# A change to a kernel

A Trainium2 kernel in raw Bass. Each change is traced through the code before it is run; then its result is given, and at the end why.

## The inputs

From the reference program:

~~~python
kernel_name = 'mk_macaron_d1_jaxref_r4_4d23a0'
_drawn_inputs = setup_inputs
def setup_inputs(seed: int=0):
    np.random.seed(seed)
    _w = jnp.asarray
    def _L0_attn_setup():
        import jax, jax.numpy as jnp
        import numpy as np
        EPS = 1e-08
        key = jax.random.key(seed)
        k0, k1, k2, k3 = jax.random.split(key, 4)
        B, S, D = (8, 512, 256)
        scale = 1.0 / np.sqrt(D)
        x = jax.random.normal(k0, (B, S, D), dtype=jnp.float32)
        Wq = jax.random.normal(k1, (D, D), dtype=jnp.float32) * scale
        Wk = jax.random.normal(k2, (D, D), dtype=jnp.float32) * scale
        Wv = jax.random.normal(k3, (D, D), dtype=jnp.float32) * scale
        return {'x': x, 'Wq': Wq, 'Wk': Wk, 'Wv': Wv}
    _L0_attn_in = _L0_attn_setup()
    def _L0_ffn_setup():
        import jax, jax.numpy as jnp
        import numpy as np
        D_MODEL = 256
        H_SHARED = 512
        H_ROUTED = 256
        N_EXPERTS = 8
        TOP_K = 2
        key = jax.random.key(seed)
        ks = jax.random.split(key, 8)
        B, T = (2, 512)
        sc_d = 1.0 / np.sqrt(D_MODEL)
        sc_hs = 1.0 / np.sqrt(H_SHARED)
        sc_hr = 1.0 / np.sqrt(H_ROUTED)
        return {'x': jax.random.normal(ks[0], (B, T, D_MODEL), dtype=jnp.float32), 'router_w': jax.random.normal(ks[1], (N_EXPERTS, D_MODEL), dtype=jnp.float32) * sc_d, 'router_bias': jnp.zeros((N_EXPERTS,), dtype=jnp.float32), 'sw1': jax.random.normal(ks[2], (D_MODEL, H_SHARED), dtype=jnp.float32) * sc_d, 'sw3': jax.random.normal(ks[3], (D_MODEL, H_SHARED), dtype=jnp.float32) * sc_d, 'sw2': jax.random.normal(ks[4], (H_SHARED, D_MODEL), dtype=jnp.float32) * sc_hs, 'ew1': jax.random.normal(ks[5], (N_EXPERTS, D_MODEL, H_ROUTED), dtype=jnp.float32) * sc_d, 'ew2': jax.random.normal(ks[6], (N_EXPERTS, H_ROUTED, D_MODEL), dtype=jnp.float32) * sc_hr}
    _L0_ffn_in = _L0_ffn_setup()
    _d = {'L0_attn_x': _L0_attn_in['x'], 'L0_attn_Wq': _L0_attn_in['Wq'], 'L0_attn_Wk': _L0_attn_in['Wk'], 'L0_attn_Wv': _L0_attn_in['Wv'], 'L0_ffn_router_w': _L0_ffn_in['router_w'], 'L0_ffn_router_bias': _L0_ffn_in['router_bias'], 'L0_ffn_sw1': _L0_ffn_in['sw1'], 'L0_ffn_sw3': _L0_ffn_in['sw3'], 'L0_ffn_sw2': _L0_ffn_in['sw2'], 'L0_ffn_ew1': _L0_ffn_in['ew1'], 'L0_ffn_ew2': _L0_ffn_in['ew2']}
    _x0 = _d['L0_attn_x']
    _d['L0_attn_x'] = jax.random.normal(jax.random.fold_in(jax.random.key(seed), 1), (8, 1024, 256), dtype=_x0.dtype)
    del _x0
    return _d
def setup_inputs(seed=0):
    import zlib
    import numpy as np
    out = dict(_drawn_inputs(seed))
    spreads = {'L0_ffn_router_bias': (0.0, 0.1)}
    factors = {}
    for name, (base, spread) in spreads.items():
        noise = np.random.default_rng([zlib.crc32(name.encode()), seed]).standard_normal(out[name].shape)
        drawn = base * np.exp(spread * noise) if base else spread * noise
        out[name] = jnp.asarray(drawn.astype(out[name].dtype))
    for name, factor in factors.items():
        out[name] = (out[name] * factor).astype(out[name].dtype)
    return out
~~~

## The kernel

This version passes the check below. Parts that the changes do not touch are left out, as marked.

~~~python
from contextlib import ExitStack
import numpy as np
import concourse.bass as bass
from concourse import mybir
F32 = mybir.dt.float32
F32R = mybir.dt.float32r
BF16 = mybir.dt.bfloat16
I32 = mybir.dt.int32
ALU = mybir.AluOpType
ACT = mybir.ActivationFunctionType
AX = mybir.AxisListType
P = 128
B, S, D = 8, 1024, 256
TOKENS = B * S
TILES = TOKENS // P
J = 4
CH = TILES // J
N = J * P
KD = D // P
FS = 512
M = FS // P
E, TOPK = 8, 2
HR = 256
BR = 2 * P
CAP = TOKENS + BR
# ... lines 26 to 39 stand in the diff
    c[:, C_ID:C_ID + P] = np.eye(P)
    c[:, C_TRI:C_TRI + P] = p[:, None] <= p[None, :]
    c[:, C_ONE:C_ONE + P] = 1.0
# ... lines 43 to 49 stand in the diff
    ang = 2.0 * np.pi * n * f / D
    fwd = np.zeros((D, D), np.float32)
    fwd[:, :NF] = np.cos(ang)
    fwd[:, NF:] = -np.sin(ang)
    fwd[:, NF] = 1.0 - 2.0 * (np.arange(D) % 2)
    w = np.full((NF, 1), 2.0 / D)
# ... lines 56 to 68 stand in the diff
    def link(self, ins):
        self.n += 1
        ins.then_inc(self.sem, 1)
    def settle(self):
        self.eng.wait_ge(self.sem, self.reg + self.n)
def run_steps(eng, step, lo, a, b, hi, unroll, tally=None, per_turn=0):
    for s in range(lo, a):
        step(s, s % unroll, s // unroll)
    n0 = tally.n if tally else 0
    with eng.Fori(0, (b - a) // unroll) as i:
        if tally:
            tally.reg = i * per_turn
        for u in range(unroll):
            step(i * unroll + (a + u), (a + u) % unroll, i + a // unroll)
    if tally:
        assert tally.n - n0 == per_turn, (tally.n - n0, per_turn)
        tally.reg = 0
        tally.n = n0 + per_turn * ((b - a) // unroll)
    for s in range(b, hi):
        step(s, s % unroll, s // unroll)
def inside(c, n):
    return not isinstance(c, int) or 0 <= c < n
def atleast(eng, sem, value):
    if not isinstance(value, int) or value > 0:
        eng.wait_ge(sem, value)
def build(nc, x, wq, wk, wv, rw, rb, sw1, sw3, sw2, ew1, ew2, c_main, c_fwd, c_inv, c_tok, c_fill, c_sign, out):
    ctx = ExitStack()
    with ctx:
        def sb(name, shape, dt):
            return ctx.enter_context(nc.sbuf_tensor(name, shape, dt))
        def sem(name):
            return ctx.enter_context(nc.semaphore(name))
        lists = nc.dram_tensor("lists", (E * CAP + SPARE, ROW), F32, kind="Internal").ap()
        results = nc.dram_tensor("results", (2 * TOKENS + 2 * SPARE, D), F32, kind="Internal").ap()
        X = sb("X", [P, TILES, D], F32)
# ... lines 104 to 110 stand in the diff
        table = sb("table", [1, 2 * PAIRS + E], I32)
        st = sb("st", [P, 2, J, 6], F32)
        mv = sb("mv", [P, 2, J, 2], F32)
        rstd = sb("rstd", [P, 2, J], F32)
        shift = sb("shift", [P, 2, J], F32)
        rstd_1 = sb("rstd_1", [P, TILES], F32)
        shift_a = sb("shift_a", [P, TILES], F32)
        plus_1 = sb("plus_1", [P, 2, J], F32)
# ... lines 119 to 126 left out
        ones_f = cst[:, C_ONE:C_ONE + P]
# ... lines 128 to 131 left out
        def place(phase, name, shape, dt, at=None):
            size = int(np.prod(shape[1:])) * (2 if dt == BF16 else 4)
            if at is None:
                at = cursor.get(phase, 0)
                cursor[phase] = (at + size + 31) // 32 * 32
            where[name] = at
            assert at + size <= region_size, (phase, name, at + size, region_size)
            return nc.alloc_sbuf_tensor_at(f"{phase}_{name}", shape, dt, offset=region_at + at)
        where = {}
        SW = {(w, h): place("a", f"sw{w}{h}", [P, 2 * FS], F32R) for w in (1, 3, 2) for h in "hl"}
        rows = place("a", "rows", [P, 2, J, ROW], F32)
        small = place("a", "small", [P, 14, J, E], F32)
        XT = {h: place("a", f"xt{h}", [P, 2, KD, N], F32R) for h in "hl"}
        gate_u = place("a", "gate_u", [P, 2, N], F32)
        sig_t = place("a", "sig_t", [E, N], F32)
        U = {h: place("a", f"u{h}", [P, M, N], F32R) for h in "hl"}
        tail_at = where["ul"] + 4 * M * N + 4 * 2 * J * (NF + 1) // 2
# ... lines 149 to 155 stand in the diff
        raw_sw.append({1: raw_sw[0][1], 3: raw_sw[0][3],
                       2: place("w", "raw_sw2_again", [P, 2 * FS], F32, where["rows"] + 2 * 4 * 2 * FS)})
        raw_rw = place("w", "raw_rw", [E, D], F32, where["small"])
        raw_rb = place("w", "raw_rb", [1, J, E], F32, where["small"] + 4 * D)
        raw_ew = {1: place("w", "raw_ew1", [P, E, KD, HR], F32, where["xth"]),
                  2: place("w", "raw_ew2", [P, E, KD, HR], F32, where["uh"])}
        XB = place("b", "xb", [P, 4, 2, ROW], F32, where["rows"])
        XBT = {h: place("b", f"xbt{h}", [P, 4, KD, 2, P], F32R, where["sw1h"] + n * 4 * 4 * KD * BR) for n, h in enumerate("hl")}
        YB = place("b", "yb", [P, 4, 2, D], F32, where["sw1h"] + 2 * 4 * 4 * KD * BR)
        W1 = {h: place("b", f"w1{h}", [P, 3, KD * HR], F32R, where["xth"] + n * 4 * 3 * KD * HR) for n, h in enumerate("hl")}
        HB = place("b", "hb", [P, 2, 2 * HR], F32, where["gate_u"])
        HT = {h: place("b", f"ht{h}", [P, 4, KD, BR], F32R, where[f"u{h}"]) for h in "hl"}
        goal = place("b", "goal", [P, 12, 2], I32, where["small"])
        at = [where["xth"] + (6 + i) * 4 * KD * HR for i in range(2)] + [where["sig_t"], where["ul"] + 4 * M * N]
        raw_w = [place("b", f"raw_w{i}", [P, KD, D], F32, at[i]) for i in range(3)]
        raw_fwd = place("b", "raw_fwd", [P, KD, D], F32, at[3])
# ... lines 172 to 178 stand in the diff
        PX = place("t", "px", [P, J, D], F32)
        FQ = place("t", "fq", [P, 2, J, D], F32)
        TA = place("t", "ta", [P, J, HM], F32)
        TB = place("t", "tb", [P, J, HM], F32)
# ... lines 183 to 189 stand in the diff
        s_passed = sem("passed")
        s_const, s_small, s_raw, s_raw_e = sem("const_in"), sem("small_ok"), sem("raw_in"), [sem("raw_e1"), sem("raw_e2")]
# ... lines 192 to 200 left out
        s_ops, s_xout, s_gated = sem("o_ps"), sem("x_out"), sem("gates_ok")
        s_scat = [sem("scattered0"), sem("scattered1")]
        s_ends, s_tcol, s_trow, s_table, s_tail = (sem("ends_ok"), sem("table_col"), sem("table_ps"), sem("table_ok"),
                                                   sem("tail_rows"))
        s_xb = [sem(f"xb_in{i}") for i in range(4)]
        s_bps, s_bh, s_bl, s_mm1, s_gelu = sem("xb_ps"), sem("xb_h"), sem("xb_l"), sem("h1_ps"), sem("gelu_ok")
        s_goal, s_w1h, s_w1l, s_hh, s_hl, s_yps, s_yok = sem("goal_ok"), sem("w1_h"), sem("w1_l"), sem("ht_h"), sem("ht_l"), sem("y_ps"), sem("y_ok")
        s_ysc = [sem(f"y_out{i}") for i in range(4)]
        s_yg, s_comb, s_txn, s_full, s_atp, s_ah, s_al = (sem("yg_in"), sem("combined"), sem("a_xn"), sem("shift_added"),
# ... lines 210 to 216 left out
        s_f = [sem(f"f_in{i}") for i in range(4)]
        s_fc, s_store = sem("f_combined"), sem("stored")
# ... lines 219 to 225 stand in the diff
        def _(sp):
            sp.dma_start(cst[:], c_main).then_inc(s_const, 16)
            sp.dma_start(tok[:], c_tok).then_inc(s_const, 16)
            def shared_weights(layer):
                for w, src in ((1, sw1), (3, sw3), (2, sw2)):
                    k = KD if w != 2 else M
                    sp.dma_start(raw_sw[layer][w][:].rearrange("p (k n) -> p k n", k=k),
                                 src.rearrange("(k p) n -> p k n", p=P)).then_inc(s_raw, 16)
            sp.dma_start(raw_rw[:], rw).then_inc(s_raw, 16)
            for j in range(J):
                sp.dma_start(raw_rb[:, j, :], rb.rearrange("(a e) -> a e", a=1)).then_inc(s_raw, 16)
            shared_weights(0)
# ... lines 238 to 244 stand in the diff
                sp.dma_start(X[:, bass.ds(c * J, J), :], x_d[:, bass.ds(c * J, J), :]).then_inc(s_x[par], 16)
            run_steps(sp, load_x, 0, 2, CH, CH, 2)
            def phase_b(layer):
                sp.wait_ge(s_ends, layer + 1)
                for e in range(E):
                    end = sp.value_load(table[0:1, 2 * PAIRS + e:2 * PAIRS + e + 1], min_val=e * CAP,
                                        max_val=e * CAP + TOKENS)
                    sp.dma_start(lists[bass.ds(end, BR), :], fill[e * BR:(e + 1) * BR, :]).then_inc(s_tail, 16)
                sp.wait_ge(s_spare, 16)
                sp.wait_ge(s_table, layer + 1)
                sp.wait_ge(s_tail, E * 16 * (layer + 1))
                for h in range(2):
# ... lines 257 to 267 stand in the diff
            phase_b(0)
            for i, src in enumerate((wk, wv, wq)):
                sp.dma_start(raw_w[i][:], src.rearrange("(k p) n -> p k n", p=P)).then_inc(s_mat, 16)
            sp.dma_start(raw_fwd[:], c_fwd.rearrange("(k p) n -> p k n", p=P)).then_inc(s_mat, 16)
# ... lines 272 to 279 stand in the diff
            sp.wait_ge(s_comb, CH)
# ... lines 281 to 293 stand in the diff
            ch = Tally(pool, s_pool)
            def rstd_of(q, count, chunk=None):
                pool.wait_ge(s_var, count)
                apart(pool)
                ch.link(pool.tensor_scalar(rstd[:, q, :], mv[:, q, :, 1], LN_EPS, 1.0, ALU.add, ALU.mult))
                ch.link(pool.tensor_tensor(shift[:, q, :], mv[:, q, :, 0], neg_one[:], ALU.mult))
# ... lines 300 to 302 left out
                if chunk is None:
                    pool.tensor_tensor(shift[:, q, :], shift[:, q, :], rstd[:, q, :], ALU.mult).then_inc(s_rstd, 1)
                else:
# ... lines 306 to 311 left out
                    pool.tensor_copy(shift_a[:, bass.ds(chunk * J, J)], shift[:, q, :]).then_inc(s_rstd, 1)
            def steps_a(layer):
                g0, v0 = CH * layer, 2 * CH * layer
                def step(s, par, half):
                    if inside(s + 3, CH):
                        rstd_of(1 - par, s + (v0 + 4))
                    if inside(s + 1, CH):
                        c, g, q = s + 1, s + (g0 + 1), 1 - par
                        pool.wait_ge(s_slot, g + 1)
# ... lines 321 to 328 stand in the diff
                                    pool.indirect_dma_start(
                                        out=lists,
                                        out_offset=bass.IndirectOffsetOnAxis(ap=slots[:, q, k, j:j + 1], axis=0),
                                        in_=rows[:, q, j, :], in_offset=None).then_inc(s_scat[h], 16)
                return step
            def phase_b(layer):
                def step(n, u, q):
                    pool.wait_ge(s_yok, n + (PAIRS * layer + 1))
                    apart(pool)
                    for blk in range(2):
                        pool.indirect_dma_start(
                            out=results,
                            out_offset=bass.IndirectOffsetOnAxis(ap=goal[:, u, blk:blk + 1], axis=0),
                            in_=YB[:, u % 4, blk, :], in_offset=None).then_inc(s_ysc[u % 4], 16)
# ... lines 343 to 346 left out
            def attention(s, par, half, meanwhile=None):
# ... lines 348 to 354 left out
                if prev:
                    pool.wait_ge(s_kvd, s)
                    atleast(pool, s_cps, s - 1)
                    if par == 1:
# ... lines 359 to 362 left out
                        pool.tensor_tensor(PX[:, 3, :], PX[:, 2, :], KV[:, 3, :], ALU.add).then_inc(s_px, 1)
                    else:
# ... lines 365 to 368 left out
                        pool.tensor_tensor(PX[:, 2, :], PX[:, 1, :], KV[:, 2, :], ALU.add).then_inc(s_px, 1)
# ... lines 370 to 376 left out
                if prev:
# ... lines 378 to 381 left out
                    pool.tensor_tensor(fq[:, :, hi], TB[:], TA[:], ALU.subtract).then_inc(s_pc, 1)
# ... lines 383 to 385 left out
                    pool.tensor_tensor(fq[:, :, hi], fq[:, :, hi], RB[:, J:, 1:NF], ALU.mult).then_inc(s_p, 1)
# ... lines 387 to 392 left out
        def _(act):
# ... lines 394 to 402 left out
            def steps_a(layer):
# ... lines 404 to 415 left out
                def step(s, par, half):
                    now, nxt, far = inside(s, CH), inside(s + 1, CH), inside(s + 2, CH)
                    if now:
                        high_u(s, 0)
                        high_u(s, 1)
                        sigmoid_gate(s, 2)
                    if nxt:
                        act.wait_ge(s_rt, s + (g0 + 2))
                        atleast(act, s_logit, s + (g0 + 1))
                        act.activation(sig_t[:], bank[0:E, 6, :], ACT.Sigmoid).then_inc(s_rsig, 1)
                    if now:
                        high_u(s, 2)
                        sigmoid_gate(s, 3)
                    if nxt:
                        act.wait_ge(s_logit, s + (g0 + 2))
                        atleast(act, s_gated, s + (g0 + 1))
                        copy(prob[:].rearrange("p j e -> p (j e)"), bank[:, 7, 0:J * E]).then_inc(s_prob, 1)
                    if far:
                        act.wait_ge(s_rstd, s + (v0 + 3))
                        for h in range(2):
                            atleast(act, s_scat[h], s * 64 + 64 * (g0 + 1) if now else 64 * g0)
                        for j in range(J):
                            ins = act.activation(rows[:, par, j, 0:D],
                                                 X[:, bass.ds((s + 2) * J + j, 1), :].rearrange("p a d -> p (a d)"),
                                                 ACT.Identity, bias=shift[:, par, j:j + 1], scale=rstd[:, par, j:j + 1])
                        ins.then_inc(s_xn, 1)
                    if now:
                        high_u(s, 3)
                    if nxt:
                        sigmoid_gate(s + 1, 0)
                        sigmoid_gate(s + 1, 1)
                    if far:
                        act.wait_ge(s_tps, s + (g0 + 3))
                        copy(XT["h"][:, par, :, :], bank[:, 0:2, :]).then_inc(s_xh, 1)
# ... lines 450 to 458 left out
            def phase_b(layer):
                p0 = PAIRS * layer
                def rows_high(s, u):
                    act.wait_ge(s_bps, s + (p0 + 3))
# ... lines 463 to 470 left out
                def step(s, u, q):
                    par = u % 2
                    if isinstance(s, int) and s < 0:
                        weight_high(s, u)
                        rows_high(s, u)
                    elif inside(s + 2, PAIRS):
                        rows_high(s, u)
                        weight_high(s, u)
                    if inside(s, PAIRS):
                        act.wait_ge(s_mm1, s + (p0 + 1))
                        atleast(act, s_hl, s + (p0 - 1))
                        act.activation(HB[:, par], bank[:, 2 + par, :], ACT.Gelu).then_inc(s_gelu, 1)
# ... lines 483 to 491 stand in the diff
                power, inverse = SQ[:, part, 0:NF + 1], RB[:, part]
                kq_ps = bank[:, 2:4, :].rearrange("p b (j d) -> p (b j) d", j=2)
                if now:
                    act.wait_ge(s_kps, s + 1)
                    act.activation(SQ[:, 0:J], kq_ps, ACT.Square).then_inc(s_ksq, 1)
                    atleast(act, s_kvd, s)
# ... lines 498 to 548 left out
            run_steps(act, attention, -2, 4, CH - 2, CH, 2, ca, ACT_T)
# ... lines 550 to 554 left out
            step_a(-1, 1, -1)
            attention(CH + 1, 1, CH // 2)
# ... lines 557 to 574 stand in the diff
                pe.matmul(o, a("h"), b("h"), start=first, stop=False)
                pe.matmul(o, a("h"), b("l"), start=False, stop=False)
                return pe.matmul(o, a("l"), b("h"), start=False, stop=last)
# ... lines 578 to 585 left out
            def steps_a(layer):
# ... lines 587 to 647 left out
                def table_rows():
                    pe.wait_ge(s_tcol, layer + 1)
                    for i in range(2):
                        ins = pe.transpose(bank[0:1, 7, 256 + i * PAIRS:256 + (i + 1) * PAIRS], blocks[0:PAIRS, i:i + 1],
                                           ident[0:PAIRS, 0:PAIRS])
                    ins.then_inc(s_trow, 1)
                def step(s, par, half):
# ... lines 655 to 666 stand in the diff
                        hidden(s + 1, 1 - par, 1)
                        ranks(s + 1, 1 - par)
                    if far:
                        transposes(s + 2, par)
                    if now:
                        down(s, par, 0)
                        down(s, par, 1)
                pe.wait_ge(s_wlo, 4 + 3 * layer)
                return step
            def phase_b(layer):
                p0 = PAIRS * layer
# ... lines 678 to 684 left out
                def step(s, u, q):
                    par = u % 2
                    if inside(s + 2, PAIRS):
                        slot = (u + 2) % 4
                        pe.wait_ge(s_xb[slot], (q * 3 + (u + 2) // 4) * 16 + (YW[slot] // 2 * layer + 16))
                        atleast(pe, s_bl, s + (p0 + 1))
                        if isinstance(s, int) and s == -1:
                            pe.wait_ge(s_xout, 2 * CH * (layer + 1))
# ... lines 693 to 699 left out
                    if inside(s, PAIRS):
                        pe.wait_ge(s_bl, s + (p0 + 1))
                        pe.wait_ge(s_w1h, s + (p0 + 1))
                        pe.wait_ge(s_w1l, s + (p0 + 1))
# ... lines 704 to 713 left out
                    if inside(s - 2, PAIRS):
                        pe.wait_ge(s_hl, s + (p0 - 1))
# ... lines 716 to 809 left out
        def _(dve):
# ... lines 811 to 813 left out
            def bc(a, n):
                return a.to_broadcast(n)
# ... lines 816 to 834 left out
            def steps_a(layer):
# ... lines 836 to 843 left out
                def route(c):
# ... lines 845 to 870 left out
                    dve.tensor_tensor_scan(inc_b[:, 1].rearrange("p e j -> p (e j)"), res_j,
                                           slotv.rearrange(flat), 0.0, ALU.mult, ALU.add).then_inc(s_mask, 1)
                def gate(c):
# ... lines 874 to 899 left out
                    ins.then_inc(s_gated, 1)
                def places(c, par):
# ... lines 902 to 907 left out
                    ch.link(dve.tensor_tensor(slotv,
                                              bank[:, 7, 64:64 + J * E].rearrange("p (e j) -> p j e", e=E),
                                              bc(carry[:].unsqueeze(1), [P, J, E]), ALU.add))
                    ch.settle()
                    ch.link(dve.tensor_tensor(carry[:], carry[:], bank[:, 7, 128:128 + E], ALU.add))
                    for k in range(TOPK):
# ... lines 914 to 919 stand in the diff
                def hidden(s, m):
                    n = s * M + (g0 * M + m)
                    gu = gate_u[:, m % 2, :]
                    dve.wait_ge(s_sig, n + 1)
                    ch.link(dve.tensor_tensor(gu, gu, bank[:, 2 + 2 * (m % 2), :], ALU.mult))
                    ch.settle()
                    dve.tensor_tensor(gu, gu, bank[:, 3 + 2 * (m % 2), :], ALU.mult).then_inc(s_u, 1)
# ... lines 927 to 929 left out
                    low(U["l"][:, m, :], gate_u[:, m % 2, :], U["h"][:, m, :]).then_inc(s_ul, 1)
                def expert_ends():
# ... lines 932 to 967 stand in the diff
                            xc = X[:, bass.ds(s * J + (2 * h - J), 2), :]
                            dve.scalar_tensor_tensor(xc, bank[:, 6 if h == 0 else 0, :].rearrange("p (j d) -> p j d", j=2),
                                                     0.5, xc, ALU.mult, ALU.add).then_inc(s_xout, 1)
                    if inside(s + 3, CH):
                        if layer == 0:
                            dve.wait_ge(s_x[1 - par], half * 16 + 32 + 16 * par)
                            apart(dve)
                        stats(s + 3, 1 - par)
# ... lines 976 to 983 stand in the diff
                        if isinstance(s, int) and s == CH - 1:
# ... lines 985 to 1007 left out
            def phase_b(layer):
                p0 = PAIRS * layer
                dve.wait_ge(s_table, layer + 1)
                dve.wait_ge(s_hps, M * CH * (layer + 1))
                def rows_low(s, u):
                    flat = "p k b t -> p (k b t)"
                    dve.wait_ge(s_bh, s + (p0 + 3))
                    low(XBT["l"][:, (u + 2) % 4].rearrange(flat), bank[:, 1 - u % 2, :],
                        XBT["h"][:, (u + 2) % 4].rearrange(flat)).then_inc(s_bl, 1)
                def weight_low(s, u):
                    e = dve.value_load(table[0:1, bass.ds(s + (PAIRS + 2), 1)], min_val=0, max_val=E - 1)
                    atleast(dve, s_mm1, s + p0)
                    dve.tensor_copy(W1["l"][:, (u + 2) % 3], EW[1, "l"][:].rearrange("p (e n) -> p e n", e=E)
                                    [:, bass.ds(e, 1), :].rearrange("p a n -> p (a n)")).then_inc(s_w1l, 1)
                def step(s, u, q):
                    par, slot = u % 2, (u + 2) % 4
                    if isinstance(s, int) and s < 0:
                        weight_low(s, u)
                        rows_low(s, u)
                    elif inside(s + 2, PAIRS):
                        rows_low(s, u)
                        weight_low(s, u)
                    if inside(s, PAIRS):
                        dve.wait_ge(s_hh, s + (p0 + 1))
                        low(HT["l"][:, u % 4].rearrange("p m t -> p (m t)"), HB[:, par],
                            HT["h"][:, u % 4].rearrange("p m t -> p (m t)")).then_inc(s_hl, 1)
                    if inside(s - 2, PAIRS):
                        dve.wait_ge(s_yps, s + (p0 - 1))
# ... lines 1036 to 1043 stand in the diff
                if inside(s - 3, CH):
                    dve.wait_ge(s_txn, s - 2)
                    for h in range(2):
                        dve.wait_ge(s_aps, s * 2 + (h - 5))
                        apart(dve)
                        for i in range(2):
                            t = s * J + (2 * h + i - 3 * J)
                            xt = X[:, bass.ds(t, 1), :].rearrange("p a d -> p (a d)")
                            ins = dve.scalar_tensor_tensor(xt, xt, rstd_1[:, bass.ds(t, 1)],
                                                           bank[:, h, i * D:(i + 1) * D], ALU.mult, ALU.add)
                        ins.then_inc(s_aout, 1)
                if prev:
                    dve.wait_ge(s_root, s)
                    atleast(dve, s_cps, s - 1)
                    ch.settle()
                    ch.link(dve.tensor_tensor(KV[:, :, 0:NF + 1], FK[:, :, 0:NF + 1], RB[:, 0:J], ALU.mult))
                    dve.tensor_tensor(KV[:, :, hi], FK[:, :, hi], RB[:, 0:J, 1:NF], ALU.mult).then_inc(s_kvd, 1)
# ... lines 1061 to 1072 stand in the diff
                            else:
                                ch.link(ins)
# ... lines 1075 to 1077 left out
                    apart(dve)
                    stats(c, par)
                if now:
# ... lines 1081 to 1087 left out
                    dve.tensor_tensor(FK[:], FK[:], v_ps, ALU.mult).then_inc(s_vused, 1)
# ... lines 1089 to 1095 left out
                if prev:
# ... lines 1097 to 1103 left out
                    dve.tensor_tensor(fq, c_ps, fq, ALU.mult).then_inc(s_cused, 1)
# ... lines 1105 to 1129 left out
            def next_layer():
                shared_weights(1)
                step = steps_a(1)
                step(-3, 1, -2)
                return step
            step_a = attention(CH, 0, CH // 2, next_layer)
            attention(CH + 1, 1, CH // 2)
            step_a(-2, 0, -1)
            step_a(-1, 1, -1)
# ... lines 1139 to 1161 stand in the diff
    import concourse.bacc as bacc
    from concourse.bass_utils import run_bass_kernel_spmd
    nc = bacc.Bacc("TRN2", target_bir_lowering=False, num_devices=1)
    data = {f"in_{n}": np.ascontiguousarray(inputs[n]) for n in _INS}
# ... lines 1166 to 1171 left out
~~~

## The check

Each version is built for the chip and then run in the instruction-level simulator with its race detector on. The run must end, and the outputs must be finite and agree with the reference within bounds. A version can fail by a data race, a semaphore race, a deadlock, NaN or inf, wrong values, a read of memory that it has not written, or a refusal by the build. The simulator fills memory that was never written with NaN and refuses most reads of bytes that still belong to an earlier tile.

## Change 1, to the kernel above

~~~diff
--- before.py
+++ after.py
@@ -26,14 +26,15 @@
 ROW = D + 8
 PAIRS = (TOPK * TOKENS + E * (BR - 1)) // BR
 SPARE = E * BR
+WAY, LOAD, ADD, SHIFT = 10, 20, 19, 8
 TURNS = [(PAIRS - i + 3) // 4 for i in range(4)]
 LN_EPS, FFT_EPS, GATE_EPS = 1e-5, 1e-8, 1e-9
 NF = D // 2
 HM = NF - 1
 TINY = 1e-30
-DVE_A, DVE_T, POOL_T, ACT_T = 84, 36, 20, 8
+DVE_A, DVE_T, POOL_T, ACT_T = 86, 36, 20, 8
 C_ID, C_TRI, C_ONE, C_RESE, C_RESJ = 0, 128, 256, 384, 416
-C_BASE, C_ONE8, C_COL, C_END = 448, 456, 464, 465
+C_BASE, C_STEP, C_COL, C_END = 448, 456, 464, 465
 def constants():
     c = np.zeros((P, C_END), np.float32)
     p = np.arange(P)
@@ -43,7 +44,8 @@
     c[:, C_RESE:C_RESE + J * E] = (np.arange(J * E) % E != 0)
     c[:, C_RESJ:C_RESJ + J * E] = (np.arange(J * E) % J != 0)
     c[:, C_BASE:C_BASE + E] = np.arange(E) * CAP
-    c[:, C_ONE8:C_ONE8 + E] = 1.0
+    c[:, C_STEP:C_STEP + E] = 1.0
+    c[:, C_STEP + E - 1] = 1 - E
     c[:, C_COL] = p * BR
     n = np.arange(D)[:, None].astype(np.float64)
     f = np.arange(NF)[None, :].astype(np.float64)
@@ -56,13 +58,11 @@
     w[0] = 1.0 / D
     inv = np.concatenate([w * np.cos(ang.T), -w * np.sin(ang.T)]).astype(np.float32)
     inv[NF] = (1.0 - 2.0 * (np.arange(D) % 2)) / D
-    tok = np.zeros((P, TOPK, TILES), np.int32)
-    tok[:, 0] = p[:, None] + P * np.arange(TILES)[None, :]
-    tok[:, 1] = tok[:, 0] + TOKENS
-    fill = np.zeros((2 * SPARE, ROW), np.int32)
-    fill[:, D] = 2 * TOKENS + np.arange(2 * SPARE)
+    tok = (TOPK * (p[:, None] + P * np.arange(TILES)[None, :])).astype(np.float32)
+    fill = np.zeros((2 * SPARE, ROW), np.float32)
+    fill[:, D] = TOPK * TOKENS + np.arange(2 * SPARE)
     sign = ((1.0 - 2.0 * (np.arange(D) % 2)) / D).astype(np.float32).reshape(1, D)
-    return {"c_main": c, "c_sign": sign, "c_fwd": fwd, "c_inv": inv, "c_tok": tok.reshape(P, 2 * TILES), "c_fill": fill}
+    return {"c_main": c, "c_sign": sign, "c_fwd": fwd, "c_inv": inv, "c_tok": tok, "c_fill": fill}
 class Tally:
     def __init__(self, eng, sem):
         self.eng, self.sem, self.n, self.reg = eng, sem, 0, 0
@@ -104,7 +104,8 @@
         EW = {(w, h): sb(f"ew{w}_{h}", [P, E * KD * HR], F32R) for w in (1, 2) for h in "hl"}
         gates = sb("gates", [P, 2, TILES], F32)
         cst = sb("cst", [P, C_END], F32)
-        tok = sb("tok", [P, 2 * TILES], I32)
+        tok = sb("tok", [P, TILES], F32)
+        hist = sb("hist", [P, CH, E], F32)
         tri_b = sb("tri_b", [P, P], BF16)
         ones_b = sb("ones_b", [P, P], BF16)
         carry = sb("carry", [P, E], F32)
@@ -149,7 +150,8 @@
         prob = place("a", "prob", [P, J, E], F32, (tail_at + 31) // 32 * 32)
         inc_b = place("a", "inc_b", [P, 2, E, J], BF16, where["prob"] + 4 * J * E)
         slots = place("a", "slots", [P, 2, 2, J], I32, where["inc_b"] + 4 * J * E)
-        calc, blocks = small[:, 0:2].rearrange("p a j e -> p (a j) e"), small[:, 2].rearrange("p j e -> p (j e)")
+        blocks = small[:, 2].rearrange("p j e -> p (j e)")
+        plan = place("p", "plan", [P, 8, CH * E + E], F32, where["xth"])
         raw_sw = [{1: place("w", "raw_sw1", [P, 2 * FS], F32, where["rows"]),
                    3: place("w", "raw_sw3", [P, 2 * FS], F32, where["rows"] + 4 * 2 * FS),
                    2: place("w", "raw_sw2", [P, 2 * FS], F32, where["gate_u"])}]
@@ -172,7 +174,7 @@
         WF = {h: place("t", f"wf{h}", [P, KD, 3, D], F32R) for h in "hl"}
         XA = {h: place("t", f"xa{h}", [P, KD, N], F32R) for h in "hl"}
         FK = place("t", "fk", [P, J, D], F32)
-        YG = place("t", "yg", [P, 2, J, D], F32)
+        YG = place("t", "yg", [P, J, TOPK, D], F32)
         XN = place("t", "xn", [P, J, D], F32)
         SQ = place("t", "sq", [P, 2 * J, D], F32)
         KV = place("t", "kv", [P, J, D], F32)
@@ -183,7 +185,7 @@
         VT = place("t", "vt", [P, 2, N], F32)
         WI = place("t", "wi", [P, 2, D], F32)
         RB = place("t", "rb", [P, 2 * J, NF + 1], F32)
-        YF = place("f", "yf", [P, 4, 2, J, D], F32)
+        YT = [place("b", f"yt{i}", [P, TOPK * D], F32, at[i]) for i in range(4)]
         bank = ctx.enter_context(nc.psum_tensor("bank", [P, 8, 512], F32))
         def apart(eng):
             eng.sem_inc(s_passed, 1)
@@ -219,7 +221,7 @@
         s_dve, s_pool = sem("dve_chain"), sem("pool_chain")
         x_d = x.rearrange("b s d -> (b s) d").rearrange("(t p) d -> p t d", p=P)
         out_d = out.rearrange("b s d -> (b s) d").rearrange("(t p) d -> p t d", p=P)
-        res_d = results[0:2 * TOKENS, :].rearrange("(k t p) d -> p k t d", p=P, k=2)
+        res_d = results[0:TOPK * TOKENS, :].rearrange("(t p k) d -> p t (k d)", p=P, k=TOPK)
         YW = [32 * n for n in TURNS]
         block = ctx.enter_context(nc.Block())
         @block.sync
@@ -238,7 +240,7 @@
             for i, src in enumerate((ew1, ew2)):
                 sp.dma_start(raw_ew[i + 1][:].rearrange("p e k n -> p (e k) n"),
                              src.rearrange("e (k p) n -> p (e k) n", p=P)).then_inc(s_raw_e[i], 16)
-            fill = c_fill.bitcast(F32)
+            fill = c_fill
             sp.dma_start(lists[E * CAP:E * CAP + SPARE, :], fill[SPARE:2 * SPARE, :]).then_inc(s_spare, 16)
             def load_x(c, par, half):
                 atleast(sp, s_x[par], half * 16)
@@ -257,11 +259,29 @@
                     sp.wait_ge(s_scat[h], J * 16 * CH * (layer + 1))
                 p0 = PAIRS * layer
                 def step(n, slot, q):
-                    atleast(sp, s_goal, n + (p0 - 3) if not isinstance(n, int) or n >= 4 else 0)
-                    row = sp.value_load(table[0:1, bass.ds(n, 1)], min_val=0, max_val=E * CAP + SPARE - BR)
-                    sp.dma_start(XB[:, slot, :, :],
-                                 lists[bass.ds(row, BR), :].rearrange("(b p) r -> p b r", p=P)).then_inc(s_xb[slot], 16)
-                run_steps(sp, step, 0, 4, PAIRS - 3, PAIRS, 4)
+                    if inside(n, PAIRS):
+                        atleast(sp, s_goal, n + (p0 - 3) if not isinstance(n, int) or n >= 4 else 0)
+                        row = sp.value_load(table[0:1, bass.ds(n, 1)], min_val=0, max_val=E * CAP + SPARE - BR)
+                        sp.dma_start(XB[:, slot, :, :], lists[bass.ds(row, BR), :]
+                                     .rearrange("(b p) r -> p b r", p=P)).then_inc(s_xb[slot], 16)
+                    if layer:
+                        last_part(n, slot, q)
+                def last_part(n, slot, q):
+                    if inside(n - WAY, PAIRS):
+                        done = (slot + 2) % 4
+                        sp.wait_ge(s_ysc[done], (q + (slot + 2) // 4) * 32 + (YW[done] - 32 * (WAY // 4)))
+                    if inside(n - LOAD - 4, TILES):
+                        sp.wait_ge(s_fc, n - (LOAD + 3))
+                        if slot == 3:
+                            c = q - (LOAD // 4 + 1)
+                            sp.dma_start(out_d[:, bass.ds(c * J, J), :], X[:, bass.ds(c * J, J), :]).then_inc(s_store, 16)
+                    if inside(n - LOAD, TILES):
+                        sp.dma_start(YT[slot][:], res_d[:, bass.ds(n - LOAD, 1), :]
+                                     .rearrange("p a d -> p (a d)")).then_inc(s_f[slot], 16)
+                if layer == 0:
+                    run_steps(sp, step, 0, 4, PAIRS - 3, PAIRS, 4)
+                else:
+                    run_steps(sp, step, 0, LOAD + 4, PAIRS - 3, TILES + LOAD + 4, 4)
             def results_in(layer):
                 for i in range(4):
                     sp.wait_ge(s_ysc[i], YW[i] * (layer + 1))
@@ -272,8 +292,8 @@
             results_in(0)
             def load_results(c, par, half):
                 atleast(sp, s_comb, c)
-                for k in range(2):
-                    sp.dma_start(YG[:, k, :, :], res_d[:, k, bass.ds(c * J, J), :]).then_inc(s_yg, 16)
+                sp.dma_start(YG[:].rearrange("p j k d -> p j (k d)"),
+                             res_d[:, bass.ds(c * J, J), :]).then_inc(s_yg, 16)
                 if isinstance(c, int) and c == 0:
                     sp.dma_start(WI[:], c_inv.rearrange("(k p) n -> p k n", p=P)).then_inc(s_inv, 16)
             run_steps(sp, load_results, 0, 2, CH, CH, 2)
@@ -281,13 +301,6 @@
             sp.wait_ge(s_atp, CH)
             shared_weights(1)
             phase_b(1)
-            results_in(1)
-            def load_last(c, slot, q):
-                atleast(sp, s_fc, c - 3)
-                for k in range(2):
-                    sp.dma_start(YF[:, slot, k, :, :], res_d[:, k, bass.ds(c * J, J), :]).then_inc(s_f[slot], 16)
-            sp.wait_ge(s_yok, 2 * PAIRS)
-            run_steps(sp, load_last, 0, 4, CH, CH, 4)
             sp.wait_ge(s_store, 16 * CH)
         @block.gpsimd
         def _(pool):
@@ -321,8 +334,11 @@
                         for k in range(TOPK):
                             for h in range(2):
                                 atleast(pool, s_scat[h], g * 64 + 32 * k)
-                                ch.link(pool.tensor_copy(rows[:, q, 2 * h:2 * h + 2, D:D + 1].bitcast(I32),
-                                                         tok[:, bass.ds(c * J + (k * TILES + 2 * h), 2)].unsqueeze(2)))
+                                number = rows[:, q, 2 * h:2 * h + 2, D:D + 1]
+                                if k == 0:
+                                    ch.link(pool.tensor_copy(number, tok[:, bass.ds(c * J + 2 * h, 2)].unsqueeze(2)))
+                                else:
+                                    ch.link(pool.tensor_scalar(number, number, 1.0, 1.0, ALU.add, ALU.mult))
                                 ch.settle()
                                 apart(pool)
                                 for j in (2 * h, 2 * h + 1):
@@ -483,9 +499,15 @@
                         act.wait_ge(s_gelu, s + (p0 + 1))
                         atleast(act, s_yps, s + (p0 - 3))
                         copy(HT["h"][:, u % 4].rearrange("p m t -> p (m t)"), HB[:, par]).then_inc(s_hh, 1)
+                    if layer and inside(s - SHIFT, TILES):
+                        if isinstance(s, int) and s == SHIFT:
+                            act.wait_ge(s_xout, 4 * CH)
+                        xt = X[:, bass.ds(s - SHIFT, 1), :].rearrange("p a d -> p (a d)")
+                        act.activation(xt, xt, ACT.Identity,
+                                       bias=shift_a[:, bass.ds(s - SHIFT, 1)]).then_inc(s_full, 1)
                 act.wait_ge(s_table, layer + 1)
                 act.wait_ge(s_hps, M * CH * (layer + 1))
-                run_steps(act, step, -2, 12, PAIRS - 11, PAIRS, 12)
+                run_steps(act, step, -2, 12, PAIRS - 11, TILES + SHIFT if layer else PAIRS, 12)
             def attention(s, par, half):
                 prev, now, nxt, far = inside(s - 1, CH), inside(s, CH), inside(s + 1, CH), inside(s + 2, CH)
                 part = slice(0 if now else J, 2 * J if prev else J)
@@ -557,18 +579,6 @@
             act.wait_ge(s_aps, 2 * CH)
             run_steps(act, step_a, 0, 2, CH - 2, CH, 2)
             phase_b(1)
-            def add_shift(c, par, half):
-                for j in range(J):
-                    t = c * J + j
-                    xt = X[:, bass.ds(t, 1), :].rearrange("p a d -> p (a d)")
-                    ins = act.activation(xt, xt, ACT.Identity, bias=shift_a[:, bass.ds(t, 1)])
-                ins.then_inc(s_full, 1)
-            act.wait_ge(s_xout, 4 * CH)
-            run_steps(act, add_shift, 0, 2, CH, CH, 2)
-            def store(c, par, half):
-                act.wait_ge(s_fc, c + 1)
-                act.dma_start(out_d[:, bass.ds(c * J, J), :], X[:, bass.ds(c * J, J), :]).then_inc(s_store, 16)
-            run_steps(act, store, 0, 2, CH, CH, 2)
         @block.tensor
         def _(pe):
             def three(o, a, b, first, last):
@@ -655,12 +665,12 @@
                     now, nxt, far = inside(s, CH), inside(s + 1, CH), inside(s + 2, CH)
                     if now:
                         hidden(s, par, 2)
-                    if isinstance(s, int) and s == CH - 1:
-                        table_rows()
                     if nxt:
                         router(s + 1, 1 - par)
                     if now:
                         hidden(s, par, 3)
+                    if isinstance(s, int) and s == CH - 1:
+                        table_rows()
                     if nxt:
                         probabilities(s + 1, 1 - par)
                         hidden(s + 1, 1 - par, 0)
@@ -914,6 +924,7 @@
                         ch.link(dve.tensor_tensor(prod2[:, k], pick2[:, k], slotv, ALU.mult))
                     ch.settle()
                     ch.link(dve.tensor_reduce(few[:, 8:8 + 2 * J].rearrange("p (k j) -> p k j", k=2), prod2, AX.X, ALU.add))
+                    ch.link(dve.tensor_copy(hist[:, bass.ds(c, 1), :], carry[:].unsqueeze(1)))
                     ch.settle()
                     dve.tensor_copy(slots[:, par], few[:, 8:8 + 2 * J].rearrange("p (k j) -> p k j",
                                                                                  k=2)).then_inc(s_slot, 1)
@@ -932,36 +943,50 @@
                     ch.settle()
                     dve.tensor_copy(table[:, 2 * PAIRS:2 * PAIRS + E], carry[0:1, :]).then_inc(s_ends, 1)
                 def block_table():
-                    n8, m, nb, cb, past = calc[:, 0], calc[:, 1].bitcast(I32), calc[:, 2], calc[:, 3], calc[:, 4:6]
-                    sums, left, col = calc[:, 6, 0:2], calc[:, 7, 0:1], cst[:, C_COL:C_COL + 1]
-                    ch.settle()
-                    dve.wait_ge(s_gated, CH * (layer + 1))
-                    ch.link(dve.tensor_tensor(n8, carry[:], cst[:, C_BASE:C_BASE + E], ALU.subtract))
-                    ch.settle()
-                    ch.link(dve.tensor_scalar(m, n8, float(BR - 1), None, ALU.add))
-                    ch.settle()
-                    ch.link(dve.tensor_scalar(m, m, 8, 8, ALU.logical_shift_right, ALU.logical_shift_left))
-                    ch.settle()
-                    ch.link(dve.tensor_copy(nb, m))
-                    ch.settle()
-                    ch.link(dve.tensor_tensor_scan(cb, cst[:, C_ONE8:C_ONE8 + E], nb, 0.0, ALU.mult, ALU.add))
-                    ch.settle()
-                    ch.link(dve.tensor_scalar(past[:, 0], cb, col, None, ALU.is_le))
-                    ch.settle()
-                    ch.link(dve.tensor_tensor(past[:, 1], past[:, 0], nb, ALU.mult))
-                    ch.settle()
-                    ch.link(dve.tensor_reduce(sums, past, AX.X, ALU.add))
-                    ch.settle()
-                    ch.link(dve.tensor_tensor(left, col, sums[:, 1:2], ALU.subtract))
-                    ch.link(dve.tensor_scalar(blocks[:, 1:2], sums[:, 0:1], float(E - 1), None, ALU.min))
-                    ch.settle()
-                    dve.scalar_tensor_tensor(blocks[:, 0:1], sums[:, 0:1], float(CAP), left,
-                                             ALU.mult, ALU.add).then_inc(s_tcol, 1)
+                    G = CH * E
+                    used, whole = plan[:, 0, 0:G], plan[:, 1, 0:G].bitcast(I32)
+                    begun, cum, at, jump, past, prod = (plan[:, i] for i in range(2, 8))
+                    base, col = cst[:, C_BASE:C_BASE + E], cst[:, C_COL:C_COL + 1]
+                    groups = "p (c e) -> p c e"
+                    ch.link(dve.memset(begun[:, 0:E], 0.0))
+                    ch.link(dve.memset(cum[:, 0:1], 0.0))
+                    ch.settle()
+                    ch.link(dve.tensor_tensor(used.rearrange(groups, e=E), hist[:], bc(base.unsqueeze(1), [P, CH, E]),
+                                              ALU.subtract))
+                    ch.settle()
+                    ch.link(dve.tensor_scalar(whole, used, float(BR - 1), None, ALU.add))
+                    ch.settle()
+                    ch.link(dve.tensor_scalar(whole, whole, 8, 8, ALU.logical_shift_right, ALU.logical_shift_left))
+                    ch.settle()
+                    ch.link(dve.tensor_copy(begun[:, E:E + G], whole))
+                    ch.settle()
+                    ch.link(dve.tensor_tensor(used, begun[:, E:E + G], begun[:, 0:G], ALU.subtract))
+                    ch.link(dve.tensor_tensor(at[:, 0:G].rearrange(groups, e=E), begun[:, 0:G].rearrange(groups, e=E),
+                                              bc(base.unsqueeze(1), [P, CH, E]), ALU.add))
+                    ch.settle()
+                    ch.link(dve.tensor_tensor_scan(cum[:, 1:1 + G], ones_f, used, 0.0, ALU.mult, ALU.add))
+                    ch.settle()
+                    ch.link(dve.tensor_tensor(at[:, 0:G], at[:, 0:G], cum[:, 0:G], ALU.subtract))
+                    ch.link(dve.tensor_scalar(at[:, G:G + 1], cum[:, G:G + 1], -1.0, float(E * CAP), ALU.mult, ALU.add))
+                    ch.link(dve.tensor_scalar(past[:, 0:G], cum[:, 1:1 + G], col, None, ALU.is_le))
+                    ch.settle()
+                    ch.link(dve.tensor_tensor(jump[:, 0:G], at[:, 1:1 + G], at[:, 0:G], ALU.subtract))
+                    ch.link(dve.tensor_tensor(prod[:, 0:G].rearrange(groups, e=E), past[:, 0:G].rearrange(groups, e=E),
+                                              bc(cst[:, C_STEP:C_STEP + E].unsqueeze(1), [P, CH, E]), ALU.mult))
+                    ch.settle()
+                    ch.link(dve.tensor_tensor(jump[:, 0:G], jump[:, 0:G], past[:, 0:G], ALU.mult))
+                    ch.link(dve.tensor_reduce(blocks[:, 1:2], prod[:, 0:G], AX.X, ALU.add))
+                    ch.settle()
+                    ch.link(dve.tensor_reduce(blocks[:, 0:1], jump[:, 0:G], AX.X, ALU.add))
+                    ch.settle()
+                    dve.tensor_tensor(blocks[:, 0:1], blocks[:, 0:1], col, ALU.add).then_inc(s_tcol, 1)
                 def table_out():
                     dve.wait_ge(s_trow, layer + 1)
                     dve.tensor_copy(table[:, 0:2 * PAIRS], bank[0:1, 7, 256:256 + 2 * PAIRS]).then_inc(s_table, 1)
                 def step(s, par, half):
                     now, nxt, far = inside(s, CH), inside(s + 1, CH), inside(s + 2, CH)
+                    if isinstance(s, int) and s == CH - 1:
+                        block_table()
                     if inside(s - 1, CH):
                         for h in range(2):
                             dve.wait_ge(s_ops, s * 2 + (2 * g0 + h - 1))
@@ -976,8 +1001,6 @@
                     if now:
                         low_u(s, 0)
                         low_u(s, 1)
-                        if isinstance(s, int) and s == CH - 1:
-                            block_table()
                         hidden(s, 2)
                         low_u(s, 2)
                         hidden(s, 3)
@@ -1036,8 +1059,28 @@
                         atleast(dve, s_ysc[slot], (q * 3 + ((u + 2) // 4 - 1)) * 32 + YW[slot] * layer)
                         dve.tensor_copy(YB[:, slot].rearrange("p b d -> p (b d)"), bank[:, 6 + par, :]).then_inc(s_yok, 1)
                     if inside(s + 2, PAIRS):
-                        dve.tensor_copy(goal[:, (u + 2) % 12, :], XB[:, slot, :, D].bitcast(I32)).then_inc(s_goal, 1)
-                run_steps(dve, step, -2, 12, PAIRS - 11, PAIRS + 2, 12)
+                        dve.tensor_copy(goal[:, (u + 2) % 12, :], XB[:, slot, :, D]).then_inc(s_goal, 1)
+                def last_tile(s, u, q):
+                    t, slot = s - ADD, (u + 12 - ADD % 12) % 4
+                    xt = X[:, bass.ds(t, 1), :].rearrange("p a d -> p (a d)")
+                    dve.wait_ge(s_full, s - (ADD - 1))
+                    dve.wait_ge(s_f[slot], (q * 3 + ((u + 24 - ADD) // 4 - 5)) * 16)
+                    apart(dve)
+                    for k in range(TOPK):
+                        ins = dve.scalar_tensor_tensor(xt, YT[slot][:, k * D:(k + 1) * D], gates[:, k, bass.ds(t, 1)], xt,
+                                                       ALU.mult, ALU.add)
+                        if k == 0:
+                            ch.link(ins)
+                            ch.settle()
+                    ins.then_inc(s_fc, 1)
+                def step_and_tile(s, u, q):
+                    step(s, u, q)
+                    if inside(s - ADD, TILES):
+                        last_tile(s, u, q)
+                if layer == 0:
+                    run_steps(dve, step, -2, 12, PAIRS - 11, PAIRS + 2, 12)
+                else:
+                    run_steps(dve, step_and_tile, -2, 24, PAIRS - 11, TILES + ADD, 12, ch, 12)
             def attention(s, par, half, meanwhile=None):
                 prev, now, nxt, far = inside(s - 1, CH), inside(s, CH), inside(s + 1, CH), inside(s + 2, CH)
                 lo, hi = slice(1, NF), slice(NF + 1, D)
@@ -1061,12 +1104,12 @@
                 step_next = meanwhile() if meanwhile else None
                 if far:
                     c = s + 2
-                    dve.wait_ge(s_yg, c * 32 + 32)
+                    dve.wait_ge(s_yg, c * 16 + 16)
                     for k in range(TOPK):
                         for j in range(J):
                             t = c * J + j
                             xt = X[:, bass.ds(t, 1), :].rearrange("p a d -> p (a d)")
-                            ins = dve.scalar_tensor_tensor(xt, YG[:, k, j, :], gates[:, k, bass.ds(t, 1)], xt,
+                            ins = dve.scalar_tensor_tensor(xt, YG[:, j, k, :], gates[:, k, bass.ds(t, 1)], xt,
                                                            ALU.mult, ALU.add)
                             if k == 1 and j == J - 1:
                                 ins.then_inc(s_comb, 1)
@@ -1139,23 +1182,6 @@
             attention(CH + 2, 0, CH // 2 + 1)
             run_steps(dve, step_a, 0, 2, CH - 4, CH + 1, 2, ch, DVE_A)
             phase_b(1)
-            def last(c, slot, q):
-                dve.wait_ge(s_full, c + 1)
-                dve.wait_ge(s_f[slot], q * 32 + 32)
-                for k in range(TOPK):
-                    for j in range(J):
-                        t = c * J + j
-                        xt = X[:, bass.ds(t, 1), :].rearrange("p a d -> p (a d)")
-                        ins = dve.scalar_tensor_tensor(xt, YF[:, slot, k, j, :], gates[:, k, bass.ds(t, 1)], xt,
-                                                       ALU.mult, ALU.add)
-                        if k == 1 and j == J - 1:
-                            ins.then_inc(s_fc, 1)
-                        else:
-                            ch.link(ins)
-                    if k == 0:
-                        ch.settle()
-            dve.wait_ge(s_xout, 4 * CH)
-            run_steps(dve, last, 0, 4, CH, CH, 4, ch, 28)
 _INS = ["L0_attn_x", "L0_attn_Wq", "L0_attn_Wk", "L0_attn_Wv", "L0_ffn_router_w", "L0_ffn_router_bias", "L0_ffn_sw1",
         "L0_ffn_sw3", "L0_ffn_sw2", "L0_ffn_ew1", "L0_ffn_ew2"]
 def kernel(**inputs):
~~~

### Trace

1. Hunks, in order.
- Constants: adds `WAY, LOAD, ADD, SHIFT = 10, 20, 19, 8`; `DVE_A` 84→86; `C_ONE8` becomes `C_STEP`, last entry 1-E.
- `tok` and `fill` become float32; token numbers become 2*token+k.
- New `hist` [P,16,8]. `calc` is removed and `plan` [P,8,136] F32 is placed at `where["xth"]`.
- `YG` is reordered, `YF` becomes four `YT` of 2048 B, `res_d` is interleaved by k.
- SP: phase B of layer 1 gains `last_part`, using s_ysc, s_fc, s_f and s_store.
- Pool: the row number is incremented in place for k=1.
- ACT: the shift is added inside phase B; stores move to SP.
- PE: `table_rows` moves after `hidden(s, par, 3)`.
- DVE: `places` fills `hist`; `block_table` is rewritten and moved to the head of step CH-1; `last_tile` replaces `last`.

2. Sizes: TOKENS=8192, TILES=64, CH=16, N=512, KD=2, PAIRS=(16384+2040)//256=71. G=CH*E=128 equals the width of `ones_f`, so the scan operand matches. Each plan row holds 136 floats, so `begun[:, E:E+G]` ends at 136 and `cum[:, 1:1+G]` at 129. Both fit.

3. Table arithmetic. `whole` is each expert's count after each chunk, rounded up to 256. `begun` is shifted by one chunk, so `used` becomes rows newly begun per (chunk, expert). For block p, the passed jumps telescope to at[g]-at[0], with at[0]=0, and adding `col`=256p gives base+begun+(256p-cum[g]). Past the last group it gives E*CAP plus at most 6*256, inside SPARE=2048. The expert number is +1 seven times then -7, hence g mod 8, and 0 for spare blocks. All values stay below 2^24. The arithmetic closes.

4. Is tile t loaded after all its scatters? After chunk c at most floor((1024(c+1)+2040)/256)=4c+11 blocks are begun, indices up to 4c+10. Tile 4c is loaded at n=4c+20, where SP has waited through block n-10=4c+10. The limit is met exactly. The wait is `(q + (slot + 2) // 4) * 32 + (YW[done] - 32 * (WAY // 4))`: for n=20, q=5, slot=0, done=2, it gives 96+YW[2], three blocks on slot 2 (2, 6, 10). Correct. DVE waits on s_ysc[slot] before refilling YB, so block m+4's scatters cannot fill block m's count.

5. `last_tile` at s=19: q=1, u=7, slot=(7+5)%4=0, wait (3+(12//4-5))*16=16. Right for tile 0. At s=31, tile 12: q=2, u=7, 64=four loads on slot 0. Last s=82, tile 63: q=6, u=10, slot 3, (18+3-5)*16=256. Right. Reuse of YT waits s_fc≥n-23, which is tile t-4. DVE at s=19 needs SP step n=20, which needs block 10's scatter and goal 16. DVE has passed both by then, so no cycle appears.

6. Loops: DVE 24..60 in twelves with 12 links per turn, one for each tile. ACT 12..60, and s=8 falls in the integer prologue, so the s_xout wait is issued. SP 24..68 in fours. The hist copy adds one link per chunk, two per turn, matching 84→86.

7. YT memory: `at[0]`, `at[1]` lie after W1 (2*3*2048=12288 B), `at[2]` is the 2048 B of `sig_t`, and `at[3]` is past HT low (8192 B). `raw_w` and `raw_fwd` are loaded only after `phase_b(0)`. No live overlap is printed for layer 1.

8. `plan` memory. It covers 8*136*4=4352 B from `where["xth"]`. `XT["h"]` is [P,2,KD,N] F32R, with parity stride 2*512*4=4096 B. Rows 0 to 6 end at 3808 B. Row 7 is `prod`, and its written part `prod[:, 0:G]` covers 3808..4320. Thus bytes 4096..4320 are the first 56 columns of k=0 in the parity-1 half of `XT["h"]`. Which chunk is there? ACT's `copy(XT["h"][:, par, :, :], ...)` serves s+2 at the same parity, so chunk 15 sits in parity 1.

9. Is chunk 15 still being read? `block_table()` now runs at the head of DVE step s=15. PE step 15 starts with `hidden(s, par, 2)` and later `hidden(s, par, 3)`, with par=1. The body of PE's `hidden` is left out, but it takes the parity, and its products into banks 2 to 5 are what DVE's `hidden(s, m)` multiplies as chunk s's hidden units, whose input is the transposed chunk. Those matmuls need every token column, the first 56 included.

10. Does anything order these reads before the `prod` write? The rewritten `block_table` has only `ch.settle()`, a wait on DVE's own chain; the old s_gated wait is gone too. DVE's work of step 14 can depend on hidden units 0 and 1 of chunk 15, which PE issues at its step 14, but units 2 and 3 are PE's step 15. The DVE waits covering them, `dve.wait_ge(s_sig, n + 1)` in `hidden(s, 2)` and `hidden(s, 3)`, come after `block_table` in DVE order. The s_ops waits for chunk 14 come after it as well. In the earlier position the table still preceded `hidden(s, 2)`, but used `small`, not XT. So the DVE write and the PE read are unordered. The Trainium skill's overview says engines run in parallel and order themselves only through semaphores.

11. The parity-0 half holds chunk 14. Its PE hidden reads precede `hidden(15, 0)` in PE order, whose result DVE consumes before step 15, so that half looks closed. Only the spilled 224 bytes are open. They are hit in layer 0 already. If the write lands first, chunk 15's tokens 0..55 also get wrong shared-expert values.

12. PE's `table_rows` waits s_tcol; moving it after `hidden(s, par, 3)` does not help, because it orders PE after DVE, not DVE after PE's reads. It only lets the hidden matmuls run while the table is computed, which makes the overlap likely.

13. Pool's in-place `number + 1` for k=1 waits s_scat[h]≥64g+32, so k=0's two scatters of that half have finished. Closed.

14. Weighing: block order, scatter waits and slot reuse hold. The fault is `prod` reaching 224 bytes into the live half of `XT["h"]` while PE reads chunk 15 with no semaphore between. It arises in layer 0, ahead of any comparison of outputs, so the forecast is a data race reported on SBUF; wrong values would be its consequence.

Verdict before the run: it fails with a data race (chance of passing: 7 in 100).

### Result

The version read memory that it had not written, or went out of bounds.

~~~text
RuntimeError: Attempt to read data for sbuf tensor a_xth_57 (id: 42) accessed memory that's potentially conflicting with
  - p_plan_66 (line 140, 
~~~

## Trying a fix

Step 8, with steps 9 and 10, found this fault. The message refuses a read of `a_xth_57`, which is `XT["h"]`, over bytes of `p_plan_66`; its line 140 belongs to the plan entry, and the text is cut there. A repair must keep `plan` below byte 4096. `begun` is dead before `prod` is written, so its row can serve.

~~~diff
--- before.py
+++ after.py
@@ -152,5 +152,5 @@
         slots = place("a", "slots", [P, 2, 2, J], I32, where["inc_b"] + 4 * J * E)
         blocks = small[:, 2].rearrange("p j e -> p (j e)")
-        plan = place("p", "plan", [P, 8, CH * E + E], F32, where["xth"])
+        plan = place("p", "plan", [P, 7, CH * E + E], F32, where["xth"])
         raw_sw = [{1: place("w", "raw_sw1", [P, 2 * FS], F32, where["rows"]),
                    3: place("w", "raw_sw3", [P, 2 * FS], F32, where["rows"] + 4 * 2 * FS),
@@ -946,5 +946,5 @@
                     G = CH * E
                     used, whole = plan[:, 0, 0:G], plan[:, 1, 0:G].bitcast(I32)
-                    begun, cum, at, jump, past, prod = (plan[:, i] for i in range(2, 8))
+                    begun, cum, at, jump, past, prod = (plan[:, i] for i in (2, 3, 4, 5, 6, 2))
                     base, col = cst[:, C_BASE:C_BASE + E], cst[:, C_COL:C_COL + 1]
                     groups = "p (c e) -> p c e"
~~~

Seven rows of 544 bytes end at 3808, inside the parity-0 half, whose chunk 14 has been consumed. The last reads of `begun` make `used` and `at`; two settles follow before `prod` is written, and no link is added, so the tally stays. The risk is a second fault hidden so far: the streamed loads of layer 1 read `results` while Pool still scatters other rows, which the race detector may judge more coarsely. A pass is likelier than not. Chance of passing: 77 in 100.

The patched version passed the check.

The run confirms that keeping `plan` off the parity-1 half ends the refusal, and that no second fault shows; it was not run on a chip. The patch cures the fault and gives up no overlap. "A repair must keep `plan` below byte 4096" is too strong: bytes outside `XT["h"]` that no live tile uses would also do. "two settles follow" is false: three do. That chunk 14 "has been consumed" rests on left-out lines.

## Why change 1 failed

The rule is the check's own: it refuses most reads, through the old name, of bytes that belong to another tile. Before the change the table's scratch lay in `small`, so chunk 15's columns were left alone. A chip could be harmed too: no printed line orders the `prod` write after the TensorEngine's reads of chunk 15, whose lines in `hidden` are left out, so table products can be multiplied in place of the first 56 token columns at k=0. The Trainium skill's overview says that engines are ordered only through semaphores.

The trace in hindsight. Steps 8 to 10 reached the cause, and their numbers recount correctly. The false step is 14: "the forecast is a data race reported on SBUF". It took an unordered pair to be reported as a race, without testing the other rule of the check. `plan` and `XT["h"]` are separate tensors made by `nc.alloc_sbuf_tensor_at` over the same bytes. If the `prod` write comes first, the hidden read through the old name is a read of another tile's bytes. Step 11 followed that order ("If the write lands first") but drew only wrong values from it. In both its old and its new place `block_table()` comes before DVE's waits for hidden units 2 and 3. The move to the head of the step puts it ahead of the `s_ops` waits for chunk 14 as well, which made that order worth ranking first. Step 4's scatter count and step 7's `YT` placement hold, and the patched version passed with both unchanged.

To carry over. When scratch is laid over a double-buffered tile, compare its last written byte with the size of one half, and find which chunk's reads are still due. If the scratch write can come before a read through the old name, weigh the refusal of that read before a reported race.
